# A change to a kernel

A Trainium2 kernel in raw Bass. Each change is traced through the code before it is run; then its result is given, and at the end why.

## The inputs

The reference program's inputs, by name, type and shape:

~~~text
x: float32 [16, 256, 512]
ctx_2048: float32 [16, 256, 512]
L0_attn_Wq: float32 [512, 1024]
L0_attn_Wk: float32 [512, 256]
L0_attn_Wv: float32 [512, 256]
L0_attn_Wo: float32 [1024, 512]
L0_attn_lambda_q1: float32 [32]
L0_attn_lambda_k1: float32 [32]
L0_attn_lambda_q2: float32 [32]
L0_attn_lambda_k2: float32 [32]
L0_attn_gn_w: float32 [1024]
L0_attn_gn_b: float32 [1024]
L0_xattn_QW: float32 [256, 256]
L0_xattn_Qb: float32 [256]
L0_xattn_KW: float32 [256, 256]
L0_xattn_Kb: float32 [256]
L0_xattn_VW: float32 [256, 256]
L0_xattn_Vb: float32 [256]
L0_ffn_router_w: float32 [64, 512]
L0_ffn_w1: float32 [64, 192, 512]
L0_ffn_v1: float32 [64, 192, 512]
L0_ffn_w2: float32 [64, 192, 512]
~~~

## The kernel

This version passes the check below. Parts that the changes do not touch are left out, as marked.

~~~python
import math
from contextlib import ExitStack
import numpy as np
import concourse.bass as bass
from concourse import mybir
FP32 = mybir.dt.float32
BF16 = mybir.dt.bfloat16
I32 = mybir.dt.int32
ALU = mybir.AluOpType
ACT = mybir.ActivationFunctionType
AX = mybir.AxisListType
P = 128
B, T, D = 16, 256, 512
H, KV, DH = 16, 4, 32
TT = T // P
KC = D // P
HD = 2 * DH
UNITS = H // 2
NQK = 2 * H * DH + 2 * KV * DH
NQKV = NQK + KV * HD
ROPE_PARTS = [(0, 512), (512, 512), (1024, 256)]
BANK = 512
EXPERTS, TOPK, FF, CAP = 64, 8, 192, 64
# ... lines 24 to 29 stand in the diff
MASKED = 1e30
STEPS = [0, 2, 10, 8, 9]
HALFWAY = [0, 2, 2, 4, 9]
SLOTS = 8
# ... lines 34 to 40 stand in the diff
             ("qT", [P, UNITS, T]), ("kT", [P, 2, T]), ("ex", [P, 2, 4, 3 * P]), ("diff", [P, 2, 2, 3 * P]),
             ("diffT", [P, 2, 2, 3 * P]), ("spare", [P, 2048]), ("v", [P, TT, KV * HD]), ("v_next", [P, TT, KV * HD]),
             ("pad", [P, 2048]),
             ("wo_sb", [P, UNITS, D]), ("oT", [P, UNITS, T]),
             ("wx_sb", [P, 3, TT, T]), ("ct", [P, TT, D]), ("xn2", [P, TT, D]), ("qx", [P, 2, D])]
AT, SLAB = {}, 0
for _name, _shape in SLAB_PLAN:
    AT[_name] = SLAB
# ... lines 49 to 52 left out
class Ring:
    def __init__(self, banks, names, before, lead, per, r):
        self.names, self.done, self.at = names, 0, {}
        before = dict(before)
        for n, name in enumerate(names):
# ... lines 58 to 64 left out
    def next(self, name):
        assert self.names[self.done] == name, (self.names[self.done], name)
        self.done += 1
        return self[name]
    def ended(self):
        assert self.done == len(self.names)
# ... lines 71 to 84 left out
class Round:
    BANKS = ([4, 5], [6, 7])
    def __init__(self, key, stages, used):
        self.key, self.stages, self.names = key, stages, turn_names(stages)
        self.before = [dict(u) for u in used[0]]
        self.lead = list(used[1])
        repeats = B - 3 if key == "loop" else 1
        for k, names in enumerate(self.names):
# ... lines 93 to 98 left out
    def at(self, r):
        r = r if self.key == "loop" else None
        return [Ring(self.BANKS[k], names, self.before[k], self.lead[k], len(names) // len(self.BANKS[k]), r)
                for k, names in enumerate(self.names)]
# ... lines 103 to 109 left out
class Place:
    def __init__(self, nc, slab, base):
        self.nc, self.slab, self.base = nc, slab, base
    def at(self, name, shape, offset):
        assert offset + 4 * math.prod(shape[1:]) <= self.slab, name
        return self.nc.alloc_sbuf_tensor_at(name, shape, FP32, offset=self.base + offset)
def build(nc, x, ctx, wqkv, wo, wx, wr, cols, tabs, wexp, out, table, toks):
    with ExitStack() as stack:
        psum = stack.enter_context(nc.psum_tensor("psum", [P, 8, BANK], FP32))
        base = (nc.sbuf_base + 31) // 32 * 32
        stack.enter_context(nc.sbuf_tensor("slab", [P, SLAB // 4], FP32))
        place = Place(nc, SLAB, base)
        w_slot = [place.at(f"w_slot{n}", [P, WPAIR], at) for n, at in enumerate(SLOT_AT)]
        w_in = [stack.enter_context(nc.semaphore(f"w_in{n}")) for n in range(SLOTS)]
        found = stack.enter_context(nc.sbuf_tensor("found", [EXPERTS, CAP], FP32))
        tab = stack.enter_context(nc.sbuf_tensor("tab", [P, TAB], FP32))
        with ExitStack() as st:
            attention(nc, st, psum, place, x, ctx, wqkv, wo, wx, wr, cols, tabs, wexp, out, table, found, tab, w_slot, w_in)
        with ExitStack() as st:
            experts(nc, st, psum, wexp, out, table, toks, found, tab, w_slot, w_in)
def alone(eng):
    eng.nop(nofuse=True)
def attention(nc, st, psum, place, x, ctx, wqkv, wo, wx, wr, cols, tabs, wexp, out, table, found, tab, w_slot, w_in):
    def sb(name, shape, dt=FP32):
        return st.enter_context(nc.sbuf_tensor(name, shape, dt))
    def sem(name):
        return st.enter_context(nc.semaphore(name))
    slab = {name: place.at(name, shape, AT[name]) for name, shape in SLAB_PLAN if name not in ("pad", "spare")}
    wqkv_sb, wo_sb, wx_sb = slab["wqkv_sb"], slab["wo_sb"], slab["wx_sb"]
    wr_sb = sb("wr_sb", [P, KC, EXPERTS])
    col = sb("col", [P, COLS])
    ident = tab[:, IDENT:IDENT + P]
# ... lines 142 to 147 left out
    keys = sb("keys", [EXPERTS, CAP + T])
# ... lines 149 to 152 left out
    x1 = sb("x1", [P, TT, D])
    kx, vx = sb("kx", [P, 2, D]), sb("vx", [P, 4, T])
    pr, prT = sb("pr", [P, 4, D]), sb("prT", [P, 4, D])
# ... lines 156 to 164 left out
    prob, rest, chosen, pexp, keyed = (sb(n, [P, TT, EXPERTS]) for n in ("prob", "rest", "chosen", "pexp", "keyed"))
    top = sb("top", [P, TT, TOPK])
    consts_in, later_in = sem("consts_in"), sem("later_in")
    wqkv_in = [sem(f"wqkv_in{n}") for n in range(3)]
    made = sem("made")
    zeroed, spare_done = sem("zeroed"), sem("spare_done")
    lam_exp = sem("lam_exp")
    x_in, ctx_in, x1_load = sem("x_in"), sem("ctx_in"), sem("x1_load")
    full = {n: sem(f"bank{n}_full") for n in range(4, 8)}
    free = {n: sem(f"bank{n}_free") for n in range(4, 8)}
    stats, ve_in, rooted, normed = ([sem(f"{n}_{m}") for m in ("first", "later")]
                                    for n in ("stats", "ve_in", "rooted", "normed"))
    k_roped, rope_sum = sem("k_roped"), sem("rope_sum")
    v_in = sem("v_in")
    head_full, head_low, head_done = ([sem(f"head{h}_{n}") for h in range(2)] for n in ("full", "low", "done"))
    share_in, shared, diff_in = sem("share_in"), sem("shared"), sem("diff_in")
    gstat, gdev_in, groot, gdone = sem("gstat"), sem("gdev_in"), sem("groot"), sem("gdone")
    xmax, xnorm = sem("xmax"), sem("xnorm")
    row_in, rmax_in = sem("row_in"), sem("rmax_in")
    sorted_in = sem("sorted_in")
    out_done, row_done = sem("out_done"), sem("row_done")
    step = [None] + [sem(f"step{n}") for n in range(1, 5)]
    def begin(eng, ring, name):
        bank, turn = ring.next(name)
        eng.wait_ge(free[bank], turn)
        return psum[:, bank, :], full[bank]
    def filled(eng, ring, name):
        bank, turn = ring[name]
        eng.wait_ge(full[bank], turn)
        return psum[:, bank, :], free[bank]
# ... lines 195 to 215 left out
    def _(sp):
        def rows_of(a, i):
            return a[bass.ds(i * T, T), :].rearrange("(t p) d -> p t d", p=P)
        sp.dma_start(tab[:, :], tabs).then_inc(consts_in, 16)
        sp.dma_start(xt[:, :, :], rows_of(x, 0)).then_inc(x_in, 16)
        sp.dma_start(col[:, :], cols).then_inc(consts_in, 16)
        for n in range(3):
            s = slice(n * BANK, (n + 1) * BANK)
            sp.dma_start(wqkv_sb[:, :, s], wqkv[:, :, s]).then_inc(wqkv_in[n], 16)
        for dst, src in ((wo_sb[:, :, :], wo), (wx_sb[:, :, :, :], wx), (wr_sb[:, :, :], wr)):
# ... lines 226 to 232 stand in the diff
            turns, sums = rd.at(r)
            if 3 in rd.stages:
                b = r - 1
                if not rd.first(3):
                    sp.wait_ge(out_done, 16 * b)
                    alone(sp)
                    sp.wait_ge(normed[1], 2 * TT * b)
                    alone(sp)
                sp.dma_start(x1[:, :, :], rows_of(x, b)).then_inc(x1_load, 16)
            if rd.key == B - 1:
                bank, turn = ROUNDS["loop"].at(B - 2)[0]["qT3"]
                sp.wait_ge(full[bank], turn)
                for n in range(3):
                    weights(n)
            if rd.key == B:
                bank, turn = ROUNDS[B - 1].at(B - 1)[1][f"pv{UNITS - 1}"]
                sp.wait_ge(full[bank], turn)
# ... lines 250 to 252 left out
                sp.wait_ge(full[bank], turn)
                weights(6)
                bank, turn = sums["vx1"]
                sp.wait_ge(full[bank], turn)
                weights(7)
            if 1 in rd.stages and more:
                sp.wait_ge(normed[0], TT * (r + 2))
                alone(sp)
                sp.dma_start(xt[:, :, :], rows_of(x, r + 2)).then_inc(x_in, 16)
            if 4 in rd.stages:
                sp.wait_ge(row_in, r - 1)
                alone(sp)
                sp.dma_start(rows_of(table, r - 2), row[:, :, :]).then_inc(row_done, 16)
            if 3 in rd.stages and 2 in rd.stages:
                bank, turn = sums["vx1"]
                sp.wait_ge(full[bank], turn)
                alone(sp)
                sp.dma_start(ct[:, :, :], rows_of(ctx, r)).then_inc(ctx_in, 16)
            if 3 in rd.stages:
                emptied(sp, sums, "h1")
                alone(sp)
                sp.dma_start(rows_of(out, r - 1), x1[:, :, :]).then_inc(out_done, 16)
# ... lines 275 to 277 left out
            body(r, ROUNDS["loop"])
        body(B - 2, ROUNDS["loop"], more=False)
        for r in range(B - 1, B + 2):
            body(r, ROUNDS[r])
        sp.wait_ge(out_done, 16 * B)
        sp.wait_ge(row_done, 16 * B)
    @block.gpsimd
# ... lines 285 to 291 stand in the diff
            turns, sums = rd.at(r)
            s1, s2, s3 = (n in rd.stages for n in (1, 2, 3))
            def root(later, b, n):
                k, per = 2 * later + n, (2 * TT if later else TT)
                pool.wait_ge(stats[later], b * per + (n + 1))
                alone(pool)
                nc.gpsimd.tensor_scalar(ve[:, k:k + 1], mv[:, k, 1:2], EPS, None, ALU.add).then_inc(ve_in[later], 1)
                pool.wait_ge(ve_in[later], b * per + (n + 1))
                nc.gpsimd.tensor_tensor(rstd[:, k:k + 1], ve[:, k:k + 1], half[:, 0:1], ALU.pow).then_inc(rooted[later], 1)
            def rope(k):
# ... lines 302 to 306 left out
                nc.gpsimd.tensor_tensor(qk[:, k // 3, lo:lo + n], rope1[:, k % 2, 0:n], rope2[:, k % 2, 0:n],
                                        ALU.add).then_inc(rope_sum, 1)
            def shares(j):
                pool.wait_ge(share_in, r * UNITS + (j + 1))
                alone(pool)
                for t in range(TT):
                    for h in range(2):
                        s, k = slice(t * P, P + 2 * t * P), 4 * t + 2 * h
                        ins = nc.gpsimd.tensor_scalar(ex[:, j % 2, 2 * h, s], ex[:, j % 2, 2 * h, s],
                                                      rden[:, j % 2, k:k + 1], None, ALU.mult)
                ins.then_inc(shared, 1)
# ... lines 318 to 350 left out
    def _(act):
        act.wait_ge(zeroed, 3)
        act.wait_ge(spare_done, 16)
        act.wait_ge(made, 3)
        nc.scalar.activation(lam[:, :], dots[:, :], ACT.Exp).then_inc(lam_exp, 1)
        def body(r, rd, part="ab"):
            turns, sums = rd.at(r)
            s1, s2, s3, s4 = (n in rd.stages for n in (1, 2, 3, 4))
            def exponentials(j, h):
                act.wait_ge(head_low[h], r * UNITS + (j + 1))
                for q in (2 * h, 2 * h + 1):
                    for t in range(TT):
                        s, k = slice(t * P, P + 2 * t * P), 4 * t + q
                        ins = nc.scalar.activation(ex[:, j % 2, q, s], psum[:, q, s], ACT.Exp,
                                                   bias=low[:, j % 2, k:k + 1], scale=-1.0,
                                                   accum_out=den[:, j % 2, k:k + 1])
                ins.then_inc(head_done[h], 1)
            def turned(j):
                for h in range(2):
                    ps, freed = filled(act, turns, f"dT{j}{h}")
                    nc.scalar.copy(diffT[:, j % 2, h, :], ps[:, 0:3 * P]).then_inc(freed, 1)
            def value(t):
                ps, freed = filled(act, sums, f"kv{t}")
                act.wait_ge(k_roped, (r + 1) * TT + (t + 1))
                nc.scalar.copy(v_next[:, t, :], ps[:, 256:512]).then_inc(freed, 1)
            def halves(ring, name, dst):
                ps, freed = filled(act, ring, name)
                nc.scalar.copy(dst, ps.rearrange("p (a b) -> p a b", a=dst.shape[1])).then_inc(freed, 1)
# ... lines 379 to 384 left out
            def context_weights(q):
                act.wait_ge(xmax, (r - 1) * 4 + (q + 1))
                bank, _ = sums[f"x{q}"]
                nc.scalar.activation(pr[:, q, :], psum[:, bank, :], ACT.Exp, bias=lowx[:, q:q + 1], scale=-1.0,
                                     accum_out=denx[:, q:q + 1]).then_inc(free[bank], 1)
            def route(t):
                act.wait_ge(rmax_in, (r - 2) * TT + (t + 1))
                bank, _ = sums[f"route{t}"]
                nc.scalar.activation(pexp[:, t, :], psum[:, bank, 0:EXPERTS], ACT.Exp, bias=rnm[:, t:t + 1],
# ... lines 394 to 406 left out
            def gap2():
                if s4:
                    act.wait_ge(sorted_in, (r - 2) * (2 * CAP // 8) + 1)
                    ps, freed = filled(act, turns, "keyT")
                    alone(act)
                    nc.scalar.copy(keys[:, CAP:CAP + T], ps[0:EXPERTS, 0:T]).then_inc(freed, 1)
# ... lines 413 to 470 left out
    def _(dve):
        vec = nc.vector
        dve.wait_ge(consts_in, 16 * 2)
        vec.tensor_tensor(prod[:, 0, :], col[:, LAM:LAM + DH], col[:, LAM + DH:LAM + 2 * DH], ALU.mult)
        vec.tensor_tensor(prod[:, 1, :], col[:, LAM + 2 * DH:LAM + 3 * DH], col[:, LAM + 3 * DH:LAM + 4 * DH],
                          ALU.mult).then_inc(made, 1)
        vec.tensor_scalar(gnw[:, :], col[:, GW:GW + UNITS], 1.0 - LAMBDA_INIT, None, ALU.mult)
        vec.tensor_scalar(gnb[:, :], col[:, GB:GB + UNITS], 1.0 - LAMBDA_INIT, None, ALU.mult)
        vec.tensor_copy(ident_b[:, :], ident)
        vec.tensor_scalar(neg_qb[:, :], col[:, QB:QB + 2], -1.0, None, ALU.mult)
        vec.tensor_copy(tri_b[:, :, :], tab[:, TRI:TRI + 2 * P].rearrange("p (a b) -> p a b", a=2)).then_inc(made, 1)
        dve.wait_ge(made, 2)
        vec.tensor_reduce(dots[:, :], prod[:, :, :], AX.X, ALU.add).then_inc(made, 1)
        vec.tensor_copy(keycol[:, :], tab[:, KEY0:KEY0 + TT]).then_inc(made, 1)
        dve.wait_ge(lam_exp, 1)
        vec.scalar_tensor_tensor(out=neglam[:, :], in0=lam[:, 1:2], scalar=LAMBDA_INIT, in1=lam[:, 0:1],
                                 op0=ALU.subtract, op1=ALU.subtract).then_inc(made, 1)
        dve.wait_ge(made, 5)
        dve.wait_ge(zeroed, 3)
        def body(r, rd, part="ab"):
# ... lines 491 to 494 left out
            def after(stage, ins):
                steps[stage] += 1
                ins.then_inc(step[stage], 1)
                dve.wait_ge(step[stage], batch[stage] * STEPS[stage] + steps[stage])
# ... lines 499 to 503 left out
            def normalise(later, n, src, dst):
                k, per = 2 * later + n, (2 * TT if later else TT)
                dve.wait_ge(rooted[later], batch[3 if later else 1] * per + (n + 1))
                vec.tensor_scalar(dst, src, mv[:, k, 0:1], rstd[:, k:k + 1], ALU.subtract, ALU.mult).then_inc(normed[later], 1)
            def halves(ring, name, dst):
                ps, freed = filled(dve, ring, name)
                vec.tensor_copy(dst, ps.rearrange("p (a b) -> p a b", a=dst.shape[1])).then_inc(freed, 1)
            def rope(k):
# ... lines 512 to 517 left out
                src = ps[:, 0:n].rearrange("p (g d) -> p g d", d=DH)
# ... lines 519 to 524 left out
                ins = vec.tensor_tensor(a, src, cos.unsqueeze(1).broadcast_to([P, g, DH]), ALU.mult)
                ins.then_inc(freed if part < 2 else k_roped, 1)
            def lowest(j, h):
                dve.wait_ge(head_full[h], (r * UNITS + (j + 1)) * 2)
                for t in range(TT):
                    at = 4 * t + 2 * h
                    ins = vec.tensor_reduce(low[:, j % 2, at:at + 2], psum[:, 2 * h:2 * h + 2, t * P:P + 2 * t * P],
                                            AX.X, ALU.min)
                ins.then_inc(head_low[h], 1)
            def reciprocals(j):
# ... lines 535 to 537 left out
                vec.tensor_scalar(cmul[:, j % 2, :], rd_[:, :, 1], neglam[:, 0:1], None, ALU.mult).then_inc(share_in, 1)
            def difference(j):
                dve.wait_ge(share_in, r * UNITS + (j + 1))
                dve.wait_ge(shared, r * UNITS + (j + 1))
                for t in range(TT):
                    for h in range(2):
                        s = slice(t * P, P + 2 * t * P)
                        ins = vec.scalar_tensor_tensor(out=diff[:, j % 2, h, s], in0=ex[:, j % 2, 2 * h + 1, s],
                                                       scalar=cmul[:, j % 2, 2 * t + h:2 * t + h + 1],
                                                       in1=ex[:, j % 2, 2 * h, s], op0=ALU.mult, op1=ALU.add)
                ins.then_inc(diff_in, 1)
# ... lines 549 to 563 left out
            def residual(t):
# ... lines 565 to 567 left out
                vec.tensor_tensor(x1[:, t, :], x1[:, t, :], ps, ALU.add).then_inc(freed, 1)
                emptied(dve, sums, f"wo{t}")
                measure(1, t, x1[:, t, :])
            def insert(n):
                b = (r - 2) * (2 * CAP // 8) + 1
                src, dst = keys[:, :], found[:, 8 * n:8 * n + 8]
# ... lines 574 to 578 left out
                vec.max(dst, src).then_inc(sorted_in, 1)
                dve.wait_ge(sorted_in, b + (2 * n + 1))
                alone(dve)
                if n < CAP // 8 - 1:
                    vec.match_replace(src, dst, src, 0.0).then_inc(sorted_in, 1)
                else:
                    vec.tensor_copy(keys[:, 0:CAP], found[:, :]).then_inc(sorted_in, 1)
            def choose():
# ... lines 587 to 599 left out
                for t in range(TT):
                    vec.tensor_scalar(keyed[:, t, :], chosen[:, t, :], keycol[:, t:t + 1], None, ALU.mult)
                    ins = vec.scalar_tensor_tensor(out=row[:, t, D:ROW], in0=prob[:, t, :], scalar=r8[:, t:t + 1],
                                                   in1=chosen[:, t, :], op0=ALU.mult, op1=ALU.mult)
                ins.then_inc(row_in, 1)
# ... lines 605 to 611 left out
            def lowest_context(*queries):
                if s3:
                    for q in queries:
                        ps, _ = filled(dve, sums, f"x{q}")
                        vec.tensor_reduce(lowx[:, q:q + 1], ps, AX.X, ALU.min).then_inc(xmax, 1)
            def mixed(t):
                if s3:
                    ps, freed = filled(dve, sums, f"h{t}")
                    vec.scalar_tensor_tensor(out=x1[:, t, :], in0=ps, scalar=col[:, VB + t:VB + t + 1],
                                             in1=x1[:, t, :], op0=ALU.add, op1=ALU.add).then_inc(freed, 1)
                    emptied(dve, sums, f"h{t}")
                    measure(1, TT + t, x1[:, t, :])
            def first_half():
                if s2:
                    lowest(0, 1)
                if s3:
                    ps, freed = filled(dve, sums, "gvar")
                    vec.tensor_scalar(gve[:, :], ps[:, 0:UNITS], EPS, None, ALU.add).then_inc(freed, 1)
                if s2:
                    lowest(1, 0)
                if s1:
                    dve.wait_ge(x_in, (r + 1) * 16 + 16)
                    for t in range(TT):
                        measure(0, t, xt[:, t, :])
                if s2:
                    reciprocals(0)
                if s1:
                    for t in range(TT):
                        normalise(0, t, xt[:, t, :], xn[:, t, :])
                if s3:
                    dve.wait_ge(groot, r)
                    after(3, vec.tensor_tensor(ga[:, :], grs[:, :], gnw[:, :], ALU.mult))
                    after(3, vec.tensor_tensor(gsq[:, :], gm[:, :], ga[:, :], ALU.mult))
                    after(3, vec.tensor_tensor(gb[:, :], gnb[:, :], gsq[:, :], ALU.subtract))
                    for j in range(UNITS):
                        ins = vec.tensor_scalar(oT[:, j, :], oT[:, j, :], ga[:, j:j + 1], gb[:, j:j + 1], ALU.mult, ALU.add)
                    ins.then_inc(gdone, 1)
                if s2:
                    lowest(1, 1)
                if s1:
                    halves(turns, "xnT1", xnT[:, 2:4, :])
                if s4:
                    for t in range(TT):
                        ps, _ = filled(dve, sums, f"route{t}")
                        after(4, vec.tensor_reduce(rmx[:, t:t + 1], ps[:, 0:EXPERTS], AX.X, ALU.max))
                        vec.tensor_scalar(rnm[:, t:t + 1], rmx[:, t:t + 1], -1.0, None, ALU.mult).then_inc(rmax_in, 1)
                if s2:
                    difference(0)
                    lowest(2, 0)
                    reciprocals(1)
                if s4:
                    choose()
                if s3:
                    residual(0)
# ... lines 666 to 694 left out
            if s3:
                emptied(dve, sums, "x3")
                after(3, vec.reciprocal(rdenx[:, :], denx[:, :]))
                for q in range(4):
                    vec.tensor_scalar(pr[:, q, :], pr[:, q, :], rdenx[:, q:q + 1], None, ALU.mult).then_inc(xnorm, 1)
# ... lines 700 to 709 left out
            if s2:
                emptied(dve, sums, f"pv{UNITS - 1}")
                alone(dve)
                for j in range(UNITS):
                    ins = vec.bn_aggr(gmv[:, j, :], go6[:, j, :])
                ins.then_inc(gstat, 1)
# ... lines 716 to 721 left out
            if s2:
# ... lines 723 to 727 left out
                vec.tensor_tensor(gdev[:, :], gsq[:, :], gmv[:, :, 1], ALU.add).then_inc(gdev_in, 1)
# ... lines 729 to 731 left out
        dve.wait_ge(sorted_in, B * (2 * CAP // 8) + 1)
    @block.tensor
    def _(pe):
# ... lines 735 to 738 left out
        def mm(out_, lhsT, rhs, start, stop):
            return nc.tensor.matmul(out_, lhsT, rhs, start=start, stop=stop)
        def body(r, rd):
            turns, sums = rd.at(r)
            s1, s2, s3, s4 = (n in rd.stages for n in (1, 2, 3, 4))
            def turn(name, pieces):
                ps, done = begin(pe, turns, name)
                for n, piece in enumerate(pieces):
                    ins = nc.tensor.transpose(ps[:, n * P:(n + 1) * P], piece, ident)
                ins.then_inc(done, 1)
            def product(name, groups, n=BANK):
                ps, done = begin(pe, sums, name)
                for g, pairs in enumerate(groups):
                    for k, (lhsT, rhs) in enumerate(pairs):
                        ins = mm(ps[:, g * n:(g + 1) * n], lhsT, rhs, k == 0, k == len(pairs) - 1)
                ins.then_inc(done, 1)
            def scores(pairs):
                maps = [(j, q) for j, h in pairs for q in (2 * h, 2 * h + 1)]
                for _, q in maps:
                    diagonal = psum[:, q, 0:4 * P].rearrange("p (a b) -> p a b", a=2)[:, :, 0:P]
                    nc.tensor.matmul(diagonal, ident_b[:, :], tri_b[:, :, :], start=True, stop=False, skip_group_check=True)
                for t in range(TT):
                    for j, q in maps:
                        rows, s = slice(DH * q, DH * q + DH), slice(t * P, P + 2 * t * P)
                        ins = nc.tensor.matmul(psum[:, q, s], qT[rows, j, t * P:(t + 1) * P], kT[rows, j // 4, 0:(t + 1) * P],
                                               start=False, stop=(t == 1), skip_group_check=True)
                        if t == 1:
                            ins.then_inc(head_full[q // 2], 1)
# ... lines 767 to 770 left out
            def weigh(j):
# ... lines 772 to 775 left out
                ps, done = begin(pe, sums, f"pv{j}")
                for k in range(TT):
                    for h in range(2):
                        g = 2 * (j // 4) + h
                        ins = nc.tensor.matmul(ps[h * HD:(h + 1) * HD, k * P:T], v[:, k, g * HD:(g + 1) * HD],
                                               diffT[:, j % 2, h, k * T:k * T + T - k * P], start=(k == 0), stop=(k == 1),
                                               skip_group_check=True)
                ins.then_inc(done, 1)
# ... lines 784 to 793 left out
            def turn_weights(q):
                pe.wait_ge(xnorm, (r - 1) * 4 + (q + 1))
                turn(f"pT{q}", [pr[:, q, k * P:(k + 1) * P] for k in range(4)])
# ... lines 797 to 802 left out
            def context_scores(q):
                ps, done = begin(pe, sums, f"x{q}")
                mm(ps, qx[:, 0, q * P:(q + 1) * P], kx[:, 0, :], True, False)
                mm(ps, qx[:, 1, q * P:(q + 1) * P], kx[:, 1, :], False, True).then_inc(done, 1)
            heads = tab[:, HEADS:HEADS + P]
# ... lines 808 to 813 left out
            def late(s):
                if s2 and 1 <= s <= UNITS:
                    turn_difference(s - 1)
            def turn_chunks(name, src):
                for n in range(2):
                    turn(f"{name}{n}", [src[:, t, c * P:(c + 1) * P] for c in (2 * n, 2 * n + 1) for t in range(TT)])
# ... lines 820 to 837 left out
            if s4:
                emptied(pe, turns, "rT0")
                emptied(pe, turns, "rT1")
                for t in range(TT):
                    product(f"route{t}", [[(rT[:, c, t * P:(t + 1) * P], wr_sb[:, c, :]) for c in range(KC)]], EXPERTS)
# ... lines 843 to 845 left out
            late(1)
# ... lines 847 to 849 left out
            if s4:
                pe.wait_ge(row_in, r - 1)
                ps, done = begin(pe, turns, "keyT")
                alone(pe)
                for t in range(TT):
                    ins = nc.tensor.transpose(ps[0:EXPERTS, t * P:(t + 1) * P], keyed[:, t, :], ident)
                ins.then_inc(done, 1)
# ... lines 857 to 860 left out
            late(2)
# ... lines 862 to 866 left out
            late(3)
# ... lines 868 to 874 left out
            late(4)
# ... lines 876 to 883 left out
            late(5)
# ... lines 885 to 890 left out
            late(6)
# ... lines 892 to 896 left out
            late(7)
# ... lines 898 to 911 left out
            late(8)
# ... lines 913 to 935 left out
def experts(nc, st, psum, wexp, out, table, toks, found, tab, w_slot, w_in):
    def sb(name, shape, dt=FP32):
        return st.enter_context(nc.sbuf_tensor(name, shape, dt))
    def sem(name):
        return st.enter_context(nc.semaphore(name))
    RINGS = 4
    ident = tab[:, IDENT:IDENT + P]
    sloti, low, high = (sb(n, [EXPERTS, CAP], I32) for n in ("sloti", "low_bits", "high_bits"))
    held = sb("held", [EXPERTS, CAP])
    rowf, rows_to = sb("rowf", [EXPERTS, 2, CAP]), sb("rows_to", [EXPERTS, 2, CAP])
# ... lines 946 to 953 stand in the diff
    eh = [sb(f"eh{n}", [P, FF]) for n in range(2)]
    sig, gate = ([sb(f"{name}{n}", [P, FF]) for n in range(2)] for name in ("sig", "gate"))
    g = [sb(f"g{n}", [P, 2 * P]) for n in range(2)]
    gT = [sb(f"gT{n}", [P, 2, P]) for n in range(2)]
    y = [sb(f"y{n}", [P, D]) for n in range(RINGS)]
    rows_in = sem("rows_in")
    from_turned, to_turned, from_in = sem("from_turned"), sem("to_turned"), sem("from_in")
    toks_out, toks_in, same_in, to_in = sem("toks_out"), sem("toks_in"), sem("same_in"), sem("to_in")
# ... lines 962 to 981 stand in the diff
        @block.gpsimd
        def _(pool):
            def fetch(k):
                if k >= RINGS:
                    pool.wait_ge(gx_turned, k - RINGS + 1)
                    pool.wait_ge(wcol_in, k - RINGS + 1)
# ... lines 988 to 1008 stand in the diff
            def tokens(k):
                act.wait_ge(gx_turned, k + 1)
                nc.scalar.copy(gxT[k % 2][:, :, :], turn_ps[k % 2].rearrange("p (c s) -> p c s", c=KC)).then_inc(gxT_in, 1)
            def exponential(k):
                act.wait_ge(hidden, k + 1)
# ... lines 1014 to 1025 stand in the diff
            for k in range(PAIRS):
                if k:
                    second_half(k - 1)
                if k + 1 < PAIRS:
                    exponential(k + 1)
                gated(k)
                if k + 2 < PAIRS:
                    tokens(k + 2)
            second_half(PAIRS - 1)
        @block.vector
        def _(dve):
            vec = nc.vector
            done = [0]
            def then(ins):
                done[0] += 1
                ins.then_inc(rows_in, 1)
                dve.wait_ge(rows_in, done[0])
            then(vec.tensor_scalar(sloti[:, :], found[:, :], -1.0, float(TOKENS), ALU.mult, ALU.add))
            then(vec.tensor_scalar(low[:, :], sloti[:, :], B - 1, 8, ALU.bitwise_and, ALU.logical_shift_left))
            then(vec.tensor_scalar(high[:, :], sloti[:, :], 4, T - 1, ALU.logical_shift_right, ALU.bitwise_and))
            then(vec.tensor_tensor(tmp[:, :], low[:, :], high[:, :], ALU.add))
            then(vec.tensor_scalar(held[:, :], found[:, :], 0.5, None, ALU.is_gt))
            then(vec.tensor_tensor(rowf[:, 0, :], tmp[:, :], held[:, :], ALU.mult))
            then(vec.tensor_copy(rowf[:, 1, :], rowf[:, 0, :]))
            spare = tab[0:EXPERTS, SPARE:SPARE + CAP]
            then(vec.tensor_tensor(tmp[:, :], spare, held[:, :], ALU.mult))
            then(vec.tensor_tensor(tmp[:, :], spare, tmp[:, :], ALU.subtract))
            then(vec.tensor_tensor(rows_to[:, 0, :], tmp[:, :], rowf[:, 0, :], ALU.add))
            then(vec.tensor_copy(rows_to[:, 1, :], rows_to[:, 0, :]))
            dve.wait_ge(from_turned, 1)
# ... lines 1056 to 1075 stand in the diff
                vec.tensor_copy(wcol[k % 2][0:CAP, :], gx[m][0:CAP, D + k:D + k + 1])
                vec.tensor_copy(wcol[k % 2][CAP:P, :], gx[m][CAP:P, D + PAIRS + k:D + PAIRS + k + 1]).then_inc(wcol_in, 1)
                dve.wait_ge(eh_in, k + 1)
                vec.tensor_scalar(sig[k % 2][:, :], eh[k % 2][:, :], 1.0, None, ALU.add).then_inc(moe_step, 1)
                dve.wait_ge(moe_step, 3 * k + 1)
                vec.reciprocal(gate[k % 2][:, :], sig[k % 2][:, :]).then_inc(moe_step, 1)
                dve.wait_ge(moe_step, 3 * k + 2)
                vec.tensor_tensor(sig[k % 2][:, :], h[:, 0:FF], gate[k % 2][:, :], ALU.mult).then_inc(moe_step, 1)
                dve.wait_ge(wcol_in, k + 1)
                dve.wait_ge(moe_step, 3 * k + 3)
                for lo, to, n in ((0, 0, FF), (P, FF, FF - P)):
# ... lines 1087 to 1102 stand in the diff
            halves = [slice(0, CAP), slice(CAP, P)]
            pe.wait_ge(rows_in, 7)
            nc.tensor.transpose(turn_ps[0][:, 0:EXPERTS], rowf[:, :, :].rearrange("e a s -> e (a s)"),
                                ident[0:EXPERTS, 0:EXPERTS]).then_inc(from_turned, 1)
            pe.wait_ge(rows_in, 11)
            nc.tensor.transpose(turn_ps[1][:, 0:EXPERTS], rows_to[:, :, :].rearrange("e a s -> e (a s)"),
                                ident[0:EXPERTS, 0:EXPERTS]).then_inc(to_turned, 1)
            def turn_tokens(k):
                pe.wait_ge(gx_in[k % RINGS], 16 * (k // RINGS + 1))
                for c in range(KC):
                    ins = nc.tensor.transpose(turn_ps[k % 2][:, c * P:(c + 1) * P], gx[k % RINGS][:, c * P:(c + 1) * P], ident)
                ins.then_inc(gx_turned, 1)
            def hidden_layer(k):
                w13 = w_slot[k % SLOTS][:, 0:W13].rearrange("p (h c f) -> p h c f", h=2, c=KC)
                pe.wait_ge(gxT_in, k + 1)
                pe.wait_ge(w_in[k % SLOTS], 16 * (k // SLOTS + 1))
                for c in range(KC):
                    for h, s in enumerate(halves):
                        ins = mm(hidden_ps[k % 2][s, :], gxT[k % 2][:, c, s], w13[:, h, c, :],
                                 start=(c == 0), stop=(c == KC - 1), skip_group_check=True)
                ins.then_inc(hidden, 1)
# ... lines 1124 to 1148 stand in the diff
            pe.wait_ge(same_in, 1)
            turn_tokens(1)
            for k in range(PAIRS):
                if k + 1 < PAIRS:
                    hidden_layer(k + 1)
                turn_gated(k)
                if k:
                    merge(k - 1)
# ... lines 1157 to 1163 stand in the diff
    tri = np.where(np.arange(P)[None, :] > np.arange(P)[:, None], MASKED, 0.0)
    tabs[:, TRI:TRI + 2 * P] = np.tile(tri, (1, 2))
    tabs[:, HEADS:HEADS + P] = np.kron(np.eye(P // HD), np.full((HD, HD), 1.0 / HD))
    inv = (1.0 / np.float32(10000.0) ** (np.arange(0, DH, 2, dtype=np.float32) / np.float32(DH))).astype(np.float32)
    angle = (np.arange(T, dtype=np.float32)[:, None] * inv[None, :]).astype(np.float32).astype(np.float64)
    for t in range(TT):
        a = angle[t * P:(t + 1) * P]
        cos, sin = np.concatenate([np.cos(a), np.cos(a)], 1), np.concatenate([-np.sin(a), np.sin(a)], 1)
        for n, by in enumerate((1.0, -SCALE)):
            at = (n * TT + t) * DH
            tabs[:, COS + at:COS + at + DH] = by * cos
            tabs[:, SIN + at:SIN + at + DH] = by * sin
# ... lines 1176 to 1182 stand in the diff
def kernel(x, ctx_2048, L0_attn_Wq, L0_attn_Wk, L0_attn_Wv, L0_attn_Wo, L0_attn_lambda_q1, L0_attn_lambda_k1,
           L0_attn_lambda_q2, L0_attn_lambda_k2, L0_attn_gn_w, L0_attn_gn_b, L0_xattn_QW, L0_xattn_Qb, L0_xattn_KW,
           L0_xattn_Kb, L0_xattn_VW, L0_xattn_Vb, L0_ffn_router_w, L0_ffn_w1, L0_ffn_v1, L0_ffn_w2):
    import concourse.bacc as bacc
    from concourse.bass_utils import run_bass_kernel_spmd
    heads = np.array([[4 * (2 * (j // 4) + h) + j % 4 for h in range(2)] for j in range(UNITS)]).reshape(-1)
    pairs = np.concatenate([np.arange(0, DH, 2), np.arange(1, DH, 2)])
    inner = np.concatenate([i * DH + pairs for i in range(2)])
    q_cols = (heads[:, None] * HD + inner[None, :]).reshape(-1)
    k_cols = (np.arange(KV)[:, None] * HD + inner[None, :]).reshape(-1)
    o_rows = (heads[:, None] * HD + np.arange(HD)[None, :]).reshape(-1)
    a = {k: np.asarray(w) for k, w in locals().items() if k.startswith("L0_")}
    def columns(v):
        return v.reshape(-1, P).T
    lams = np.concatenate([a[f"L0_attn_lambda_{n}"] for n in ("q1", "k1", "q2", "k2")])
    cols = np.concatenate([columns(a["L0_attn_gn_w"][o_rows]), columns(a["L0_attn_gn_b"][o_rows]),
                           columns(a["L0_xattn_Qb"]), columns(a["L0_xattn_Kb"]), columns(a["L0_xattn_Vb"]),
                           np.broadcast_to(lams, (P, 4 * DH))], axis=1)
    w13 = np.concatenate([a["L0_ffn_w1"], a["L0_ffn_v1"]], axis=1)
    w13 = w13.transpose(0, 2, 1).reshape(2, PAIRS, KC, P, 2 * FF).transpose(1, 3, 0, 2, 4)
    w2 = a["L0_ffn_w2"].reshape(2, PAIRS, FF, D)
    w2a = w2[:, :, :P].transpose(1, 2, 0, 3)
    w2b = w2[:, :, P:].transpose(1, 0, 2, 3)
    wexp = np.concatenate([w13.reshape(PAIRS, P, W13), w2a.reshape(PAIRS, P, W2A), w2b.reshape(PAIRS, P, W2B)], axis=2)
    arrays = {
        "x": np.asarray(x).reshape(TOKENS, D),
        "ctx": np.asarray(ctx_2048).reshape(TOKENS, D),
        "wqkv": chunks(np.concatenate([a["L0_attn_Wq"][:, q_cols], a["L0_attn_Wk"][:, k_cols], a["L0_attn_Wv"]], 1)),
        "wo": chunks(a["L0_attn_Wo"][o_rows]),
        "wx": np.stack([chunks(a[f"L0_xattn_{n}W"].T) for n in "QKV"], 1),
        "wr": chunks(a["L0_ffn_router_w"].T),
        "cols": cols,
        "tabs": constants(),
        "wexp": wexp,
    }
# ... lines 1218 to 1226 stand in the diff
~~~

## The check

Each version is built for the chip and then run in the instruction-level simulator with its race detector on. The run must end, and the outputs must be finite and agree with the reference within bounds. A version can fail by a data race, a semaphore race, a deadlock, NaN or inf, wrong values, a read of memory that it has not written, or a refusal by the build. The simulator fills memory that was never written with NaN and refuses most reads of bytes that still belong to an earlier tile.

## Change 1, to the kernel above

~~~diff
--- before.py
+++ after.py
@@ -24,6 +24,8 @@
 TOKENS = B * T
 ROW = D + EXPERTS
 PAIRS = EXPERTS // 2
+QUADS = PAIRS // 2
+SPARES = 2 * P
 LAMBDA_INIT = 0.8 - 0.6 * math.exp(0.0)
 EPS = 1e-5
 SCALE = 1.0 / math.sqrt(DH)
@@ -34,7 +36,7 @@
 W13, W2A, W2B = 2 * KC * 2 * FF, 2 * D, D
 WPAIR = W13 + W2A + W2B
 SLOT_BYTES = WPAIR * 4
-IDENT, TRI, HEADS, COS, SIN, KEY0, SPARE, SPCOL, TAB = 0, 128, 384, 512, 640, 768, 770, 834, 835
+IDENT, TRI, HEADS, COS, SIN, KEY0, SPARE, SPCOL, TAB = 0, 128, 384, 512, 640, 768, 770, 834, 836
 GW, GB, QB, KB, VB, LAM, COLS = 0, 8, 16, 18, 20, 22, 150
 SLAB_PLAN = [("wqkv_sb", [P, KC, NQKV]), ("xt", [P, TT, D]), ("xn", [P, TT, D]), ("xnT", [P, KC, T]),
              ("rope1", [P, 2, BANK]), ("rope2", [P, 2, BANK]), ("qk", [P, TT, NQK]),
@@ -226,7 +228,8 @@
             sp.dma_start(dst, src).then_inc(later_in, 16)
         sp.dma_start(ct[:, :, :], rows_of(ctx, 0)).then_inc(ctx_in, 16)
         sp.wait_ge(zeroed, 3)
-        sp.dma_start(out[TOKENS:TOKENS + 2 * CAP, :], pr[:, 0, :]).then_inc(spare_done, 16)
+        spare_rows = out[TOKENS:TOKENS + SPARES, :].rearrange("(n p) d -> p n d", p=P)
+        sp.dma_start(spare_rows, pr[:, 0:2, :]).then_inc(spare_done, 16)
         def weights(n):
             sp.dma_start(w_slot[n][:, :], wexp[n]).then_inc(w_in[n], 16)
         def body(r, rd, more=True):
@@ -285,7 +288,7 @@
     def _(pool):
         nc.gpsimd.memset(half[:, :], -0.5).then_inc(zeroed, 1)
         nc.gpsimd.memset(keys[:, :], 0.0).then_inc(zeroed, 1)
-        nc.gpsimd.memset(pr[:, 0, :], 0.0).then_inc(zeroed, 1)
+        nc.gpsimd.memset(pr[:, 0:2, :], 0.0).then_inc(zeroed, 1)
         pool.wait_ge(zeroed, 3)
         pool.sem_inc(sorted_in, 1)
         def body(r, rd, part="ab"):
@@ -946,8 +949,9 @@
     tmp = sb("tmp", [EXPERTS, CAP])
     from_idx, to_idx = sb("from_idx", [P, PAIRS], I32), sb("to_idx", [P, PAIRS], I32)
     to_f, moved, dup = (sb(n, [P, PAIRS]) for n in ("to_f", "moved", "dup"))
-    tokrow = sb("tokrow", [P, PAIRS, CAP])
-    same = sb("same", [P, PAIRS, CAP])
+    cross = sb("cross", [P, QUADS, 2, CAP])
+    same = [sb(f"same{n}", [P, QUADS, CAP]) for n in range(2)]
+    shifted, seen = sb("shifted", [P, QUADS]), sb("seen", [P, QUADS])
     gx = [sb(f"gx{n}", [P, ROW]) for n in range(RINGS)]
     wcol = [sb(f"wcol{n}", [P, 1]) for n in range(2)]
     gxT = [sb(f"gxT{n}", [P, KC, P]) for n in range(2)]
@@ -962,20 +966,26 @@
     gx_in = [sem(f"gx_in{n}") for n in range(RINGS)]
     added, gx_turned, gxT_in, wcol_in = sem("added"), sem("gx_turned"), sem("gxT_in"), sem("wcol_in")
     hidden, eh_in, g_in, g_turned, gT_in = (sem(n) for n in ("hidden", "eh_in", "g_in", "g_turned", "gT_in"))
-    y_full, y_second, merged, y_in = (sem(n) for n in ("y_full", "y_second", "merged", "y_in"))
+    y_full, y_second, merged, crossed = (sem(n) for n in ("y_full", "y_second", "merged", "crossed"))
+    first_in, last_in = sem("first_in"), sem("last_in")
+    inner_in, cross_in = sem("inner_in"), sem("cross_in")
     moe_step = sem("moe_step")
     turn_ps = [psum[:, n, :] for n in range(2)]
     hidden_ps = [psum[:, 2 + n, 0:2 * FF] for n in range(2)]
-    gate_ps = [psum[:, 4 + n, 0:2 * P] for n in range(2)]
-    y_ps = [psum[:, 6 + n, :] for n in range(2)]
+    gate_ps = psum[:, 4, 0:2 * P]
+    y_ps = [psum[:, 5 + n, :] for n in range(3)]
     with nc.Block() as block:
         @block.sync
         def _(sp):
             sp.wait_ge(rows_in, 10)
-            sp.dma_start(toks, rows_to[0:PAIRS, 0, :]).then_inc(toks_out, 16)
-            sp.wait_ge(toks_out, 16)
-            everyone = toks.rearrange("k c -> (k c)").unsqueeze(0).broadcast_to([P - CAP, PAIRS * CAP])
-            sp.dma_start(tokrow[CAP:P, :, :].rearrange("p k c -> p (k c)"), everyone).then_inc(toks_in, 16)
+            for h in range(2):
+                for pp, to in enumerate((toks[0].rearrange("(q h c) -> h q c", h=2, c=CAP), toks[1].rearrange("(h q c) -> h q c", h=2, c=CAP))):
+                    src = rows_to[h * PAIRS:(h + 1) * PAIRS, 0, :]
+                    sp.dma_start(to[h], src[pp::2, :]).then_inc(toks_out, 16)
+            sp.wait_ge(toks_out, 64)
+            sp.dma_start(cross[:, :, :, :].rearrange("p q h c -> p (q h c)"), toks[0].unsqueeze(0).broadcast_to([P, PAIRS * CAP])).then_inc(toks_in, 16)
+            sp.dma_start(same[1][CAP:P, :, :].rearrange("p q c -> p (q c)"),
+                         toks[1, 0:QUADS * CAP].unsqueeze(0).broadcast_to([P - CAP, QUADS * CAP])).then_inc(toks_in, 16)
             for k in range(SLOTS, PAIRS):
                 sp.wait_ge(y_full, k - SLOTS + 1)
                 sp.dma_start(w_slot[k % SLOTS][:, :], wexp[k]).then_inc(w_in[k % SLOTS], 16)
@@ -988,21 +998,23 @@
                 nc.gpsimd.indirect_dma_start(
                     out=gx[k % RINGS][:, :], out_offset=None, in_=table,
                     in_offset=bass.IndirectOffsetOnAxis(ap=from_idx[:, k:k + 1], axis=0)).then_inc(gx_in[k % RINGS], 16)
-            def add(k):
-                pool.wait_ge(y_in, k + 1)
-                if k:
-                    pool.wait_ge(added, 16 * k)
+            def add(k, done):
+                pool.wait_ge(done, k // 2 + 1)
                 nc.gpsimd.indirect_dma_start(
                     out=out, out_offset=bass.IndirectOffsetOnAxis(ap=to_idx[:, k:k + 1], axis=0),
                     in_=y[k % RINGS][:, :], in_offset=None, compute_op=ALU.add).then_inc(added, 16)
             pool.wait_ge(from_in, 1)
             for k in range(RINGS):
                 fetch(k)
-            pool.wait_ge(to_in, 1)
-            for k in range(PAIRS):
-                if k + RINGS < PAIRS:
-                    fetch(k + RINGS)
-                add(k)
+            pool.wait_ge(to_in, 2)
+            for q in range(QUADS):
+                for k in (2 * q, 2 * q + 1):
+                    if k + RINGS < PAIRS:
+                        fetch(k + RINGS)
+                if q:
+                    pool.wait_ge(added, 32 * q)
+                add(2 * q + 1, last_in)
+                add(2 * q, first_in)
             pool.wait_ge(added, PAIRS * 16)
         @block.scalar
         def _(act):
@@ -1014,12 +1026,12 @@
                 nc.scalar.activation(eh[k % 2][:, :], hidden_ps[k % 2][:, 0:FF], ACT.Exp, scale=-1.0).then_inc(eh_in, 1)
             def gated(k):
                 act.wait_ge(g_turned, k + 1)
-                nc.scalar.copy(gT[k % 2][:, :, :], gate_ps[k % 2].rearrange("p (a s) -> p a s", a=2)).then_inc(gT_in, 1)
+                nc.scalar.copy(gT[k % 2][:, :, :], gate_ps.rearrange("p (a s) -> p a s", a=2)).then_inc(gT_in, 1)
             def second_half(k):
                 if k >= RINGS:
-                    act.wait_ge(added, 16 * (k - RINGS + 1))
+                    act.wait_ge(added, 32 * ((k - RINGS) // 2 + 1))
                 act.wait_ge(y_full, k + 1)
-                nc.scalar.copy(y[k % RINGS][CAP:P, :], y_ps[k % 2][CAP:P, :]).then_inc(y_second, 1)
+                nc.scalar.copy(y[k % RINGS][CAP:P, :], y_ps[k % 3][CAP:P, :]).then_inc(y_second, 1)
             tokens(0)
             exponential(0)
             tokens(1)
@@ -1056,20 +1068,38 @@
             vec.tensor_copy(from_idx[0:CAP, :], turn_ps[0][0:CAP, 0:PAIRS])
             vec.tensor_copy(from_idx[CAP:P, :], turn_ps[0][CAP:P, PAIRS:EXPERTS]).then_inc(from_in, 1)
             dve.wait_ge(to_turned, 1)
-            vec.tensor_copy(to_idx[0:CAP, :], turn_ps[1][0:CAP, 0:PAIRS])
+            vec.tensor_copy(to_f[0:CAP, :], turn_ps[1][0:CAP, 0:PAIRS])
             vec.tensor_copy(to_f[CAP:P, :], turn_ps[1][CAP:P, PAIRS:EXPERTS]).then_inc(same_in, 1)
             late = slice(CAP, P)
+            target = [to_f[:, :].rearrange("p (q n) -> p n q", n=2)[:, n, :] for n in range(2)]
+            index = [to_idx[:, :].rearrange("p (q n) -> p n q", n=2)[:, n, :] for n in range(2)]
             dve.wait_ge(same_in, 1)
-            dve.wait_ge(toks_in, 16)
-            vec.tensor_tensor(same[late, :, :], tokrow[late, :, :], to_f[late, :].unsqueeze(2).broadcast_to([P - CAP, PAIRS, CAP]),
-                              ALU.is_equal).then_inc(same_in, 1)
-            vec.tensor_scalar(moved[late, :], to_f[late, :], -1.0, tab[late, SPCOL:SPCOL + 1], ALU.mult, ALU.add).then_inc(same_in, 1)
-            dve.wait_ge(same_in, 3)
-            vec.tensor_reduce(dup[late, :], same[late, :, :], AX.X, ALU.max).then_inc(same_in, 1)
-            dve.wait_ge(same_in, 4)
-            vec.tensor_tensor(moved[late, :], moved[late, :], dup[late, :], ALU.mult).then_inc(same_in, 1)
-            dve.wait_ge(same_in, 5)
-            vec.tensor_tensor(to_idx[late, :], to_f[late, :], moved[late, :], ALU.add).then_inc(to_in, 1)
+            dve.wait_ge(toks_in, 32)
+            def equal(dst, tokens, rows, n):
+                held_by = target[n][rows, :].unsqueeze(2).broadcast_to(list(tokens.shape))
+                return vec.tensor_tensor(dst, tokens, held_by, ALU.is_equal)
+            step = [0]
+            def then_dup(ins):
+                step[0] += 1
+                ins.then_inc(inner_in, 1)
+                dve.wait_ge(inner_in, step[0])
+            def moved_where(flags, rows, n, dst):
+                then_dup(vec.tensor_scalar(shifted[rows, :], target[n][rows, :], -1.0, tab[rows, SPCOL + n:SPCOL + n + 1], ALU.mult, ALU.add))
+                then_dup(vec.tensor_tensor(shifted[rows, :], shifted[rows, :], flags, ALU.mult))
+                return vec.tensor_tensor(dst, target[n][rows, :], shifted[rows, :], ALU.add)
+            vec.tensor_copy(index[0][0:CAP, :], target[0][0:CAP, :])
+            equal(same[0][late, :, :], cross[late, :, 0, :], late, 0).then_inc(cross_in, 1)
+            equal(same[1][late, :, :], same[1][late, :, :], late, 1).then_inc(cross_in, 1)
+            dve.wait_ge(cross_in, 2)
+            then_dup(vec.tensor_reduce(dup[late, 0:QUADS], same[0][late, :, :], AX.X, ALU.max))
+            then_dup(vec.tensor_reduce(dup[late, QUADS:PAIRS], same[1][late, :, :], AX.X, ALU.max))
+            moved_where(dup[late, 0:QUADS], late, 0, index[0][late, :]).then_inc(to_in, 1)
+            then_dup(moved_where(dup[late, QUADS:PAIRS], late, 1, target[1][late, :]))
+            everyone = cross[:, :, :, :].rearrange("p q h c -> p q (h c)")
+            equal(everyone, everyone, slice(0, P), 1).then_inc(cross_in, 1)
+            dve.wait_ge(cross_in, 3)
+            then_dup(vec.tensor_reduce(seen[:, :], everyone, AX.X, ALU.max))
+            moved_where(seen[:, :], slice(0, P), 1, index[1][:, :]).then_inc(to_in, 1)
             def silu(k):
                 h, m = hidden_ps[k % 2], k % RINGS
                 dve.wait_ge(gx_in[m], 16 * (k // RINGS + 1))
@@ -1087,16 +1117,23 @@
                     ins = vec.scalar_tensor_tensor(out=g[k % 2][:, to:to + n], in0=h[:, FF + lo:FF + lo + n], scalar=wcol[k % 2][:, 0:1],
                                                    in1=sig[k % 2][:, lo:lo + n], op0=ALU.mult, op1=ALU.mult)
                 ins.then_inc(g_in, 1)
-            def first_half(k):
+            def last_pair(k):
                 dve.wait_ge(merged, k + 1)
-                vec.tensor_copy(y[k % RINGS][0:CAP, :], y_ps[k % 2][0:CAP, :]).then_inc(y_in, 1)
+                vec.tensor_copy(y[k % RINGS][0:CAP, :], y_ps[k % 3][0:CAP, :]).then_inc(last_in, 1)
+            def first_pair(q):
+                k = 2 * q
+                dve.wait_ge(crossed, q + 1)
+                vec.tensor_copy(y[k % RINGS][:, :], y_ps[k % 3]).then_inc(first_in, 1)
             silu(0)
             for k in range(PAIRS):
+                if k >= 3 and k % 2:
+                    first_pair((k - 3) // 2)
                 if k + 1 < PAIRS:
                     silu(k + 1)
-                if k:
-                    first_half(k - 1)
-            first_half(PAIRS - 1)
+                if k and (k - 1) % 2:
+                    last_pair(k - 1)
+            last_pair(PAIRS - 1)
+            first_pair(QUADS - 1)
         @block.tensor
         def _(pe):
             mm = nc.tensor.matmul
@@ -1124,25 +1161,32 @@
             def turn_gated(k):
                 pe.wait_ge(g_in, k + 1)
                 for a in range(2):
-                    ins = nc.tensor.transpose(gate_ps[k % 2][:, a * P:(a + 1) * P], g[k % 2][:, a * P:(a + 1) * P], ident)
+                    ins = nc.tensor.transpose(gate_ps[:, a * P:(a + 1) * P], g[k % 2][:, a * P:(a + 1) * P], ident)
                 ins.then_inc(g_turned, 1)
             def output_layer(k):
                 w2a = w_slot[k % SLOTS][:, W13:W13 + W2A].rearrange("p (h d) -> p h d", h=2)
                 w2b = w_slot[k % SLOTS][:, W13 + W2A:WPAIR]
                 pe.wait_ge(gT_in, k + 1)
-                if k >= 2:
-                    pe.wait_ge(y_in, k - 1)
+                if k >= 3:
+                    pe.wait_ge((first_in, last_in)[(k - 3) % 2], (k - 3) // 2 + 1)
                 for h, s in enumerate(halves):
-                    mm(y_ps[k % 2][s, :], gT[k % 2][:, 0, s], w2a[:, h, :], start=True, stop=False, skip_group_check=True)
+                    mm(y_ps[k % 3][s, :], gT[k % 2][:, 0, s], w2a[:, h, :], start=True, stop=False, skip_group_check=True)
                 for h, s in enumerate(halves):
-                    ins = mm(y_ps[k % 2][s, :], gT[k % 2][s, 1, s], w2b[s, :], start=False, stop=(h == 1), skip_group_check=True)
+                    ins = mm(y_ps[k % 3][s, :], gT[k % 2][s, 1, s], w2b[s, :], start=False, stop=(h == 1), skip_group_check=True)
                 ins.then_inc(y_full, 1)
             def merge(k):
                 pe.wait_ge(y_second, k + 1)
-                if k == 0:
-                    pe.wait_ge(same_in, 2)
-                mm(y_ps[k % 2][0:CAP, :], same[CAP:P, k, :], y[k % RINGS][CAP:P, :], start=False, stop=True,
+                if k < 2:
+                    pe.wait_ge(cross_in, k + 1)
+                mm(y_ps[k % 3][0:CAP, :], same[k % 2][CAP:P, k // 2, :], y[k % RINGS][CAP:P, :], start=False, stop=True,
                    skip_group_check=True).then_inc(merged, 1)
+            def across(q):
+                k = 2 * q
+                if q == 0:
+                    pe.wait_ge(cross_in, 3)
+                pe.wait_ge(last_in, q + 1)
+                mm(y_ps[k % 3], cross[:, q, :, :].rearrange("p h c -> p (h c)"), y[(k + 1) % RINGS][:, :], start=False, stop=True,
+                   skip_group_check=True).then_inc(crossed, 1)
             pe.wait_ge(from_in, 1)
             turn_tokens(0)
             hidden_layer(0)
@@ -1157,7 +1201,10 @@
                 if k + 2 < PAIRS:
                     turn_tokens(k + 2)
                 output_layer(k)
+                if k and (k - 1) % 2:
+                    across((k - 1) // 2)
             merge(PAIRS - 1)
+            across(QUADS - 1)
 def constants():
     tabs = np.zeros((P, TAB), np.float32)
     tabs[:, IDENT:IDENT + P] = np.eye(P)
@@ -1176,7 +1223,9 @@
         tabs[:, KEY0 + t] = TOKENS - B * (t * P + np.arange(P))
     tabs[:, SPARE:SPARE + CAP] = TOKENS + np.arange(CAP)
     tabs[PAIRS:EXPERTS, SPARE:SPARE + CAP] += CAP
-    tabs[:, SPCOL] = TOKENS + np.arange(P)
+    tabs[1:EXPERTS:2, SPARE:SPARE + CAP] += P
+    for n in range(2):
+        tabs[:, SPCOL + n] = TOKENS + n * P + np.arange(P)
     return tabs
 def chunks(w):
     return np.ascontiguousarray(w.reshape(-1, P, w.shape[-1]).transpose(1, 0, 2))
@@ -1218,9 +1267,9 @@
     arrays = {k: np.ascontiguousarray(v) for k, v in arrays.items()}
     nc = bacc.Bacc("TRN2", target_bir_lowering=False, num_devices=1)
     args = [nc.dram_tensor(k, v.shape, FP32, kind="ExternalInput").ap() for k, v in arrays.items()]
-    out = nc.dram_tensor("out", (TOKENS + 2 * CAP, D), FP32, kind="ExternalOutput").ap()
+    out = nc.dram_tensor("out", (TOKENS + SPARES, D), FP32, kind="ExternalOutput").ap()
     table = nc.dram_tensor("table", (TOKENS, ROW), FP32, kind="Internal").ap()
-    toks = nc.dram_tensor("toks", (PAIRS, CAP), FP32, kind="Internal").ap()
+    toks = nc.dram_tensor("toks", (2, PAIRS * CAP), FP32, kind="Internal").ap()
     build(nc, *args, out, table, toks)
     r = run_bass_kernel_spmd(nc, [arrays], core_ids=[0])
     return r.results[0]["out"][:TOKENS].reshape(B, T, D)
~~~

### Trace

1. Hunks in diff order.
 - Constants: QUADS = 16, SPARES = 256, TAB goes from 835 to 836.
 - `out` gets 256 spare rows. They are zeroed from `pr[:, 0:2, :]`, and the memset is widened to match.
 - Tiles: `tokrow` and `same` give way to `cross` [P,16,2,64], two `same` tiles [P,16,64], `shifted` and `seen`.
 - Semaphores: `y_in` is replaced by `crossed`, `first_in`, `last_in`; `inner_in` and `cross_in` are new.
 - PSUM: `gate_ps` is bank 4 only; `y_ps` is banks 5, 6, 7.
 - SP: four writes into `toks` [2,2048] and two broadcast loads.
 - Pool: two adds per quad in flight together.
 - ACT: new counts on `added`, and `k % 3`.
 - DVE: new duplicate logic, then `last_pair` and `first_pair`.
 - PE: single gate bank, `merge`, `across`.
 - `constants` and the DRAM shapes follow.

2. Spare rows. `spare_rows` is 4096..4351 viewed as [128,2,512], and the source is `pr[:, 0:2, :]`, also [128,2,512]. SP waits `zeroed` 3, which includes the widened memset. ACT, the first engine to write `pr` later, waits `spare_done` 16. `pr` comes from `sb`, not the slab. Closed.

3. Space. `tokrow` and `same` took 8192 + 8192 bytes. `cross` takes 8192 and the two `same` tiles 4096 each, so the total is unchanged. `shifted` and `seen` add 128 bytes and `tab` 4.
 - The printed slab shapes sum to 153600. The expert tiles sum to about 49.7 KB and `found` plus `tab` to 3600, so about 206,900 bytes.
 - The Trainium skill's SBUF page gives about 208 KiB usable, 212,992 bytes. About 6 KB remain before the unknown base and small paddings. No refusal shows.

4. Token lists. SP waits `rows_in` 10. Counting the `then` calls, the tenth writes `rows_to[:, 0, :]`.
 - `src[pp::2, :]` has shape [16,64], with partition step 2 in dim 0. Is that legal? The exact one-row step is a compute-engine rule; for DMA the skill requires partitions to come from dim 0, and they do.
 - `to[h]` is also [16,64]. `toks[0]` is laid out (q h c) and `toks[1]` (h q c). The four writes are disjoint, and the wait for 64 is the full total.
 - The loads read all of `toks[0]` (2048 values) and `toks[1, 0:1024]`, the first-half tokens of odd pairs. DVE waits `toks_in` 32, again a full total.

5. Duplicate logic on DVE. `same_in` 1 sits on the second `to_f` copy, and VectorE's strict FIFO puts the first copy ahead of it.
 - `same[0]` compares `cross[late, :, 0, :]` with even targets. `same[1]` compares in place with odd targets, element onto the same element. `cross_in` 2 covers both before the reductions.
 - `inner_in` runs 1, 2 (reductions), 3, 4 (even moved), 5, 6, 7 (odd moved, written back to `target[1]`), then `cross` is compared in place and `cross_in` 3 is waited. Next come 8 (`seen`) and 9, 10. Each read after a write has a wait.
 - Is `shifted` overwritten at 5 while the even final add still reads it? No wait separates them, but this is a write after a read on one VectorE queue. The DRAIN section says the next op does not start until the pipe empties. Its warning concerns reads after writes, and the conflict here is the other kind. The exception for instructions not held gives an earlier start, still behind the reader in a same-rate stream over the same [64,16] pattern. No overtaking is shown.
 - All operands of each instruction start at partition 64 or all at 0, so the different-quadrant hang does not arise.

6. Unwritten bytes? Partitions 0..63 of both `same` tiles stay unwritten. Reads use `late` or `[CAP:P]` only. `dup` is read on `late`; `seen` and `cross` are full. `index[0]` is written for both halves and `index[1]` for all; Pool waits `to_in` 2. Closed.

7. Do the values come out right? Take token t in all four experts of a quad.
 - First pair: `merge` adds the late value into the first-half slot, and the late index moves to 4096 + p. Last pair: the same happens, with its late target now 4224 + p.
 - `across` adds the last pair's first-half value to both first-pair slots of t. The late slot goes to a spare row, so t gets each value once, and `seen` sends the last slot to 4224 + p.
 - The late last slot no longer matches, since even lists hold only tokens or 4096..4223. Odd experts' unused slots carry +P. Parity of the expert equals parity of the pair because PAIRS is 32.
 - If t is only in the late slot of the first pair, it receives `across` once there. Correct.

8. `across` accumulates with `start=False` into `y_ps[k % 3]`. Each half's first matmul in `output_layer` has `start=True` on its own two quadrants and all 512 columns, so all four quadrants have bits set and nothing clears them afterwards. The bank is reused at k + 3. `output_layer(3)` waits `first_in` 1, 4 waits `last_in` 1, 5 waits `first_in` 2, 31 waits `first_in` 15. These match pairs 0, 1, 2 and 28.

9. Gate bank. Can `turn_gated(k)` write bank 4 while ACT reads it for k - 1? `output_layer(k - 1)` waited `gT_in` k first. Closed. Banks 5..7: ACT's read precedes `merge` through `y_second`; DVE's reads follow `merged` or `crossed`. No collision.

10. The y ring. `across(0)` reads `y[1]` after `last_in` 1, whose chain includes `merged` 2 and `y_second` 2. `first_pair(0)` overwrites all of `y[0]` after `crossed` 1, behind `merge(0)`'s read. `second_half(4)` and `second_half(5)` both wait `added` 32. That includes add(0), itself behind `first_in` 1 and `crossed` 1, so `across(0)` has read `y[1]`. Middle trip 16: 32 * 7 = 224, quads 0..6, covers pair 12. Last, 31: 448, quads 0..13, covers pair 27.

11. Deadlock by hand.
 - At PE k = 2: `hidden_layer(3)`, `turn_gated(2)`, `merge(1)`, `turn_tokens(4)`, `output_layer(2)`, `across(0)`. DVE at k = 2 does `silu(3)`, then `last_pair(1)`, which frees `across(0)`. DVE at k = 3 takes `first_pair(0)` first, which frees `output_layer(3)`.
 - ACT at k = 5 needs `added` 32. Pool's trip 0 fetches need only `wcol_in` 2, so the adds go out.
 - End: `across(14)` at k = 30 meets `last_in` 15 from `last_pair(29)`. DVE at k = 31 does `first_pair(14)`, then `last_pair(31)` and `first_pair(15)`. PE ends with `merge(31)` and `across(15)`. No cycle.

12. Adds. Add(1) and add(0) are in flight together. The Trainium skill's DMA page warns that accumulates on the same bytes lose writes.
 - Do they share bytes? First-pair targets are tokens or 4096..4223; last-pair targets are tokens absent from the first pair, or 4224..4351. Within each pair they are distinct as well, so all 256 rows differ.
 - The next quad waits `added` 32q, all increments so far. Every wait is a multiple of 32, and a later quad's adds are issued only after Pool's wait for all increments before them, so no partial fill can meet it. What remains is whether the race detector takes an indirect write as the actual rows or as all of `out`; no printed line decides that.

13. Weighing. No certain fault was found. The riskiest new access is the pair of unordered accumulates into `out`, closed by `moved_where(seen[:, :], slice(0, P), 1, index[1][:, :])`, which makes the rows disjoint. The next risk is in-place `cross`, closed by `cross_in` 3. The forecast is a pass, with a data race as the main alternative.

Verdict before the run: it passes the check (chance of passing: 77 in 100).

### Result

The version failed with a data race.

~~~text
RaceCondition: Single-core race (core 0)
WRITE(shifted) without proper synchronization with prior op READ(shifted) which is DVE instruction #3313, but this WRITE is only synchronized with DVE instructions through #3312.
Prior Instruction I-6402 : DVE TensorTensor wait:S[inner_in]>=4 out=[dt.int32@to_idx_set+2048:[[32, 64], [2, 16]]] in=[dt.float32@to_f_set+2048:[[32, 64], [2, 16]], dt.float32@shifted_set+1024:[[16, 64], [1, 16]]] op=AluOpType.add  update:S[to_in]++1
Current Instruction I-6403 : DVE TensorScalarPtr out=[dt.float32@shifted_set+1024:[[16, 64], [1, 16]]] in=[dt.float32@to_f_set+2049:[[32, 64], [2, 16]], -1, dt.float32@tab_set+54339:[[836, 64], [1, 1]]] op0=AluOpType.mult reverse0=False op1=AluOpType.add reverse1=False apply_transpose=False is_tensor_scalar_addr=False is_scalar_tensor_tensor=False is_tensor_tensor_scan=False negate_second_output=False  update:S[inner_in]++1
~~~

## Trying a fix

Step 5 raised this overlap but dismissed it. Prior I-6402 is the even final add: it waits for `inner_in` 4, reads `shifted` and writes `to_idx`, then raises `to_in`. Current I-6403 is the odd `moved_where`'s first `tensor_scalar`, overwriting the same 64 partitions of `shifted`. DVE has waited only through #3312, and the reader is #3313. The even call ends in `.then_inc(to_in, 1)` outside `then_dup`, so no DVE wait covers it; that added line, with one `shifted` for both calls, set the fault off. Queue order alone is not completion. The repair can wait for that add before the odd call. `to_in` already counts it, so a wait for 1 suffices and no count moves. The odd call's final add is waited for through `inner_in` 7, before the `seen` call reuses `shifted`; the in-place writes of `same[1]`, `target[1]` and `cross` have waits too.

~~~diff
--- before.py
+++ after.py
@@ -1095,4 +1095,5 @@
             then_dup(vec.tensor_reduce(dup[late, QUADS:PAIRS], same[1][late, :, :], AX.X, ALU.max))
             moved_where(dup[late, 0:QUADS], late, 0, index[0][late, :]).then_inc(to_in, 1)
+            dve.wait_ge(to_in, 1)
             then_dup(moved_where(dup[late, QUADS:PAIRS], late, 1, target[1][late, :]))
             everyone = cross[:, :, :, :].rearrange("p q h c -> p q (h c)")
~~~

The add of I-6402 itself raises `to_in` to 1, so the new wait orders its read of `shifted` before the next write. DVE can always pass, since the increment precedes the wait on its own queue. Pool still waits for `to_in` 2, whose second increment now follows the DVE wait. No space or other count changes. The remaining risk is a hidden race later, chiefly the two unordered indirect accumulates into `out`, so a pass is likely but not certain. Chance of passing: 77 in 100.

The patched version passed the check.

The passing run confirms that waiting for the even add orders the two accesses and that no further fault was reported. It does not show what a chip would do, since the patched version was not run on one. The wait cures the race. It holds everything later on the DVE queue until the even add is done. The printed code shows no second place to mend.

## Why change 1 failed

In this check, a tile that one VectorE instruction reads may be rewritten by a later one only after a completed wait or an explicit drain covers the reader; the race message shows that queue order does not count as either. Before the change, `moved` served one duplicate calculation and nothing rewrote it after its last add, so that add could raise `to_in` with no wait on DVE.

Harm on a chip is unclear. The Trainium skill's VectorE page measures stale reads after a write. Of the start of the next op it says that it normally comes once the pipe is empty, and earlier for an op that is not held.

The trace in hindsight. Step 5 went wrong. It found the exact pair, noted "No wait separates them", then closed it by VectorE queue order, although the check includes a race detector. The printed expert code showed the habit: each rewrite of `tmp` follows a `then` that waits for the previous reader, and inside `moved_where`, `then_dup` does the same for every step but the returned add.

Its support was also false. "a same-rate stream over the same [64,16] pattern" fails on the rate: the reader is a `tensor_tensor` on fp32, limited to 1×, while the writer is a `tensor_scalar`, SBUF to SBUF with 16 elements, which meets the skill's 2×_2P conditions. The pattern over `shifted` is the same in both.

Step 11 has a small slip: the fetches of Pool's trip 0 need `gx_turned` 2 as well as `wcol_in` 2. It had no part in this failure.

Step 13 then ranked the paired adds and in-place `cross` as the riskiest accesses. Both remain unchanged in the patched version, so the detector accepts them there.

To carry over. When a helper that waits after each step returns its last instruction unwaited and is called again on the same scratch tile, check that a semaphore wait or an explicit drain covers that last read before the rewrite, even on one engine.
